# A change to a kernel

A Trainium2 kernel in raw Bass for eight cores. Each change is traced through the code before it is run; then its result is given, and at the end why.

## The inputs

From the reference program:

~~~python
kernel_name = 'mk_seq_postln_d1_jaxref_2048_6e146e'
def setup_inputs(seed: int = 0):
    np.random.seed(seed)
    _w = jnp.asarray
    def _L0_attn_setup():
        import math
        import jax, jax.numpy as jnp
        import numpy as np
        NUM_HEADS = 16
        HEAD_DIM = 128
        key = jax.random.key(seed)
        k_x, k_q, k_k, k_v, k_o = jax.random.split(key, 5)
        H = 2048
        x = jax.random.normal(k_x, (4, 4096, H), dtype=jnp.float32)
        Wq = jax.random.normal(k_q, (H, H), dtype=jnp.float32) * 0.02
        Wk = jax.random.normal(k_k, (H, H), dtype=jnp.float32) * 0.02
        Wv = jax.random.normal(k_v, (H, H), dtype=jnp.float32) * 0.02
        Wo = jax.random.normal(k_o, (H, H), dtype=jnp.float32) * 0.02
        return {'x': x, 'Wq': Wq, 'Wk': Wk, 'Wv': Wv, 'Wo': Wo}
    _L0_attn_in = _L0_attn_setup()
    def _L0_ffn_setup():
        import jax, jax.numpy as jnp
        import numpy as np
        B, S, D_IN, D_OUT, E, R = (4, 2048, 2048, 2048, 8, 16)
        SCALING = 32.0 / 16.0
        key = jax.random.key(seed)
        ks = jax.random.split(key, 7)
        return {'x': jax.random.normal(ks[0], (B, S, D_IN), jnp.float32), 'base_w': jax.random.normal(ks[1], (D_OUT, D_IN), jnp.float32) * 0.02, 'base_b': jax.random.normal(ks[2], (D_OUT,), jnp.float32) * 0.02, 'router_w': jax.random.normal(ks[3], (E, D_IN), jnp.float32) * 0.02, 'router_b': jax.random.normal(ks[4], (E,), jnp.float32) * 0.02, 'lora_A': jax.random.normal(ks[5], (E, D_IN, R), jnp.float32) * 0.02, 'lora_B': jax.random.normal(ks[6], (E, R, D_OUT), jnp.float32) * 0.02}
    _L0_ffn_in = _L0_ffn_setup()
    _d = {
        "L0_attn_x": _L0_attn_in["x"],
        "L0_attn_Wq": _L0_attn_in["Wq"],
        "L0_attn_Wk": _L0_attn_in["Wk"],
        "L0_attn_Wv": _L0_attn_in["Wv"],
        "L0_attn_Wo": _L0_attn_in["Wo"],
        "L0_ffn_base_w": _L0_ffn_in["base_w"],
        "L0_ffn_base_b": _L0_ffn_in["base_b"],
        "L0_ffn_router_w": _L0_ffn_in["router_w"],
        "L0_ffn_router_b": _L0_ffn_in["router_b"],
        "L0_ffn_lora_A": _L0_ffn_in["lora_A"],
        "L0_ffn_lora_B": _L0_ffn_in["lora_B"],
    }
    _x0 = _d["L0_attn_x"]
    _d["L0_attn_x"] = jax.random.normal(jax.random.fold_in(jax.random.key(seed), 1), (1, 8192, 2048), dtype=_x0.dtype)
    del _x0
    return _d
~~~

## The kernel

This version passes the check below. Parts that the changes do not touch are left out, as marked.

~~~python
import math
import contextlib
import numpy as np
import concourse.bass as bass
import concourse.mybir as mybir
from concourse.bass_utils import run_bass_kernel_spmd
F32 = mybir.dt.float32
F32R = mybir.dt.float32r
AF = mybir.ActivationFunctionType
ALU = mybir.AluOpType
AX = mybir.AxisListType
D = 2048
NTOK = 1024
NH = 16
SCALE = 1.0 / math.sqrt(128.0)
NEG_BIG = -1e30
EPS = 1e-5
MQ, MK, MV, MO, MF = range(5)
P1, P2, P5, P6, P3, P7, P4 = range(7)
NPH = 14
NPAIR = 5 * NPH * 4
FIRST_ROWS_EARLY = [(P1, 0), (P1, 1), (P2, 0), (P2, 1), (P5, 0), (P6, 0), (P4, 0), (P5, 1),
                    (P6, 1), (P3, 0), (P3, 1), (P4, 1), (P7, 0), (P7, 1)]
LAST_ROWS_EARLY = [(P1, 0), (P1, 1), (P2, 0), (P2, 1), (P5, 0), (P6, 0), (P4, 0), (P5, 1),
                   (P6, 1), (P4, 1), (P7, 0), (P7, 1), (P3, 0), (P3, 1)]
ORDER = {MQ: FIRST_ROWS_EARLY, MK: FIRST_ROWS_EARLY, MV: FIRST_ROWS_EARLY,
         MO: LAST_ROWS_EARLY, MF: LAST_ROWS_EARLY}
RING = {P1: (0, 0), P2: (1, 0), P5: (0, 1), P6: (1, 1), P4: (1, 0), P3: (1, 1), P7: (1, 1)}
TRAW = {P5: (0, 0), P7: (0, 1)}
SUMMED = (P5, P6, P4, P7)
SHARED = (P1, P2, P3, P7)
BESIDE = {}
# ... lines 33 to 35 left out
for b, (m, ph, u) in enumerate(
        [(MV, 11, 11), (MV, 12, 4), (MV, 12, 7), (MV, 12, 9), (MV, 12, 11),
         (MV, 13, 4), (MV, 13, 7), (MV, 13, 9),
         (MO, 1, 4), (MO, 1, 7), (MO, 1, 9), (MO, 1, 11),
         (MO, 2, 4), (MO, 2, 7), (MO, 2, 9), (MO, 2, 11)]):
    BESIDE.setdefault((m, ph), []).append((u, 2 if u in (7, 11) else 0, "av", b))
for k, (m, ph, u) in enumerate(
        [(MO, 13, 4), (MO, 13, 7), (MO, 13, 9), (MO, 13, 11),
         (MF, 0, 4), (MF, 0, 6), (MF, 0, 8), (MF, 0, 10),
         (MF, 1, 4), (MF, 1, 6), (MF, 1, 8), (MF, 1, 10),
         (MF, 2, 4), (MF, 2, 6), (MF, 2, 9), (MF, 2, 11)]):
    bk = 2 if k in (1, 3, 9, 11, 13, 14) else 0
    BESIDE.setdefault((m, ph), []).append((u, bk, "lt", k))
for n, (ph, u, bk) in enumerate([(0, 7, 2), (0, 9, 3), (0, 11, 2), (0, 13, 3),
                                 (4, 7, 0), (4, 9, 2), (4, 11, 1), (5, 7, 0)]):
# ... lines 51 to 55 left out
WIDTH = {"score": 1, "av": 2, "lt": 2, "lra": 1, "gt": 1}
LT_OF = [(n, 0) for n in range(4)] + [(n, 1) for n in range(4)] + [
    (n, j) for n in range(4, 8) for j in range(2)]
SM_AT = {}
for b in range(8):
    SM_AT[(MV * NPH + b // 2) * 4 + (2 if b % 2 == 0 else 4)] = b
for b, (m, ph, s) in enumerate([(MV, 9, 0), (MV, 9, 2), (MV, 10, 0), (MV, 10, 2),
                                (MO, 0, 0), (MO, 0, 2), (MO, 1, 0), (MO, 1, 2)]):
    SM_AT[(m * NPH + ph) * 4 + s] = 8 + b
SUMS_AT = {}
for n, (m, ph, s) in enumerate([(MO, 12, 1), (MO, 12, 2), (MO, 12, 3), (MO, 13, 0),
                                (MF, 0, 1), (MF, 0, 2), (MF, 1, 0), (MF, 1, 1),
                                (MF, 12, 1), (MF, 12, 2), (MF, 12, 3), (MF, 13, 0)]):
    SUMS_AT[(m * NPH + ph) * 4 + s] = n
AHEAD = {NPAIR - 5: (NPAIR - 4, NPAIR - 3), NPAIR - 4: (NPAIR - 2, NPAIR - 1), NPAIR - 3: (),
         NPAIR - 2: (), NPAIR - 1: ()}
SUMS_AHEAD = {NPAIR - 5: (NPAIR - 3, NPAIR - 2), NPAIR - 4: (NPAIR - 1,), NPAIR - 3: (),
              NPAIR - 2: (), NPAIR - 1: ()}
MORE_SLOTS = (NPAIR - 6, NPAIR - 5, NPAIR - 2, NPAIR - 1)
NWARM = 22
ROW_SCALES = {NPAIR - 5: 8, NPAIR - 4: 9}
LATE_STORE = {(MV, 0): 2, (MV, 3): 3, (MV, 4): 3, (MV, 13): 2}
def build_nc():
    nc = bass.Bass("TRN2", target_bir_lowering=False, dynamic_dma_scratch_size=1024)
    def din(name, shape):
        return nc.dram_tensor(name, shape, F32, kind="ExternalInput").ap()
    d_x = din("xq", [4, 4, 128, 1024])
    d_xr = din("xrows", [NTOK, D])
    d_w = [din(n, [2, 2, 2, 4, 128, 1024]) for n in ("wq", "wk", "wv", "wo", "bw")]
# ... lines 85 to 90 left out
    d_out = nc.dram_tensor("out", [NTOK, D], F32, kind="ExternalOutput").ap()
    d_qk = [nc.dram_tensor(n, [16, 128, 4, 256], F32, kind="Internal").ap()
            for n in ("q_rows", "k_rows")]
    d_v = nc.dram_tensor("v_rows", [NTOK, D], F32, kind="Internal").ap()
    def prod(f):
        return ORDER[f // NPH][f % NPH][0]
    def cols(f):
        return ORDER[f // NPH][f % NPH][1]
    def has_eye(w):
        f, s = w // 4, w % 4
        return (f >= MF * NPH and prod(f) in (P1, P5, P6, P3, P7) and s // 2 == cols(f))
# ... lines 102 to 119 left out
    def s_first(x):
        return groups[x // 4] * 4 + x % 4
    def s_last(x):
        return s_first(x) + (4 if prod(groups[x // 4]) in SHARED else 0)
    def s_group(m, pi, q=0):
        return 4 * group_of[m * NPH + ORDER[m].index((pi, q))]
# ... lines 126 to 133 left out
    for m in range(5):
        o = m * NPH * 4
        for p in range(4):
            for k, t in (("s1", {MQ: 8, MO: 12, MF: 12}.get(m, 4)),
# ... lines 138 to 140 left out
                sum_at.setdefault(o + t + p, []).append((k, m, p))
    def evicted_dve(f):
        return (f // NPH) * 24 + 2 * max(0, f % NPH - 1)
    def zones(m):
        return (0, 1, 2, 3) if m < MV else (0, 1, 2, 2) if m == MV else (0, 3, 2, 1)
    def stored(m, ph):
        if m > MV:
            return []
        za, zb, zc, zd = zones(m)
        return {P2: [(zc, 0, 0)], P3: [(zd, 0, 1)], P7: [(zb, 1, 1), (za, 1, 0)]}.get(
            ORDER[m][ph][0], [])
    def stores_before(z, q, m, ph=0):
        return sum(zz == z and ORDER[mm][pp][1] == q
                   for mm in range(m + 1) for pp in range(NPH) if (mm, pp) < (m, ph) and mm <= MV
                   for zz, _, _ in stored(mm, pp))
    def out_count(kind, m, ph):
        return sum(k == kind for key in BESIDE if key <= (m, ph) for _, _, k, _ in BESIDE[key])
    OUT = {"score": "sc_out", "av": "av_out", "lt": "lt_out", "lra": "lra_out", "gt": "gt_out"}
    with contextlib.ExitStack() as ctx:
        def sbuf(name, cols):
            return ctx.enter_context(nc.sbuf_tensor(name, [128, cols], F32))
        XR = sbuf("XR", 4 * 4096)
        SR = sbuf("SR", 4 * 2048)
        AC = sbuf("AC", 4 * 4096)
        WH = sbuf("WH", 2 * 2048)
        WR = sbuf("WR", 4 * 1024)
        with nc.sbuf_tensor("TW", [128, 4 * 1024], F32) as TW:
            pass
        WX = sbuf("WX", 2 * 2048)
        MISC = sbuf("MISC", 3328)
        I128 = sbuf("I128", 128)
        MSK = sbuf("MSK", 32)
        RB = sbuf("RB", 8)
        EPSV = sbuf("EPSV", 1)
        ST = sbuf("ST", 48)
        SUMS = sbuf("SUMS", 8)
        NEGMU = sbuf("NEGMU", 8)
        SSQ = sbuf("SSQ", 8)
        STD = sbuf("STD", 8)
        RSTD = sbuf("RSTD", 8)
        GS = sbuf("GS", 160)
        LASTS = sbuf("LASTS", 24)
        PARTS = sbuf("PARTS", 20)
        PS = ctx.enter_context(nc.psum_tensor("PS", [128, 4096], F32))
        def xq(m, i, j, p=None):
            b = ((1 - i if m == MF else i) * 2 + j) * 4096
            return XR[:, b:b + 4096] if p is None else XR[:, b + p * 1024:b + (p + 1) * 1024]
        QT, KT, QS = MISC[:, 0:1024], MISC[:, 1024:2048], MISC[:, 2048:3072]
        VT = [MISC[:, 0:1024], MISC[:, 1024:2048]]
        BD = MISC[:, 2048:3072]
        AT = AC[:, 3 * 4096:4 * 4096]
        SC = [AT[:, b * 256:(b + 1) * 256] for b in range(16)]
        PT = [MISC[:, 3072:3328]] + SC[:15]
        XT = [(MISC, TW, TW, MISC, TW, TW, TW, TW)[n][:, o:o + 2048]
              for n, o in enumerate((0, 0, 2048, 0, 0, 2048, 0, 2048))]
        LARW = MISC[:, 0:2176]
        LGM = MISC[:, 2176:2720]
        MIDT = [MISC[:, 2720:3232], MISC[:, 0:512]]
        LB_L0 = AC[:, 4096:4096 + 1024]
        LB_L1E = AC[:, 4096 + 1024:4096 + 2048]
        LB_L1 = xq(MF, 0, 0)[:, 0:1024]
        BIAS = xq(MF, 0, 0)[:, 1024:3072]
        JUNK, JUNK2 = xq(MF, 1, 0)[:, 0:2048], xq(MF, 1, 0)[:, 2048:4096]
        names = (["w_sum", "w_hi", "w_lo", "s1_sum", "s2_sum", "s4_sum", "s3_sum", "s_hi",
                  "s_lo", "mm", "ev_act", "ev_dve", "x12", "x21", "x22", "const_ld",
                  "set_up", "q_ld", "k_ld", "q_arr", "score", "sc_out", "sm_sub", "sm_exp",
                  "at_out", "av_mm", "av_out", "bd_zero", "bd_fill", "ln_sum", "ln_std",
                  "ln_nrm", "lt_mm", "lt_out", "la_ld", "la_diff", "lra_mm", "lra_out",
                  "g_dd", "g_exp", "g_mid", "gt_mm", "gt_out", "lb0_ld", "lb1e_ld", "lb1_ld",
                  "lb_diff", "bias_ld", "last_mm", "part_sum", "part_sq",
                  "next_sum", "next_sq", "last_sum", "last_dev", "last_nb", "act_nrm", "row_nb", "last_nrm", "zeros", "warm", "half_w", "half_x", "half_whi",
                  "half_xhi", "half_wlo", "half_xlo"]
                 + [f"x11_{p}" for p in range(4)] + [f"raw{k}" for k in range(4)]
                 + [f"traw{k}" for k in range(4)] + [f"xt{n}" for n in range(8)]
                 + [f"pst{z}{q}" for z in range(4) for q in range(2)]
                 + ["vt0", "vt1"] + [f"out{k}" for k in range(8)])
        S = {n: ctx.enter_context(nc.semaphore(n)) for n in names}
        block = ctx.enter_context(nc.Block())
        def slot(x, low):
            b = (x % 4) * 2048 + low * 1024
            return SR[:, b:b + 1024]
        def wslot(w, low):
            b = (w % 2) * 2048 + low * 1024
            return (WX if w in MORE_SLOTS else WH)[:, b:b + 1024]
        def ring(w):
            return WR[:, (w % 4) * 1024:(w % 4 + 1) * 1024]
        def tsum(w):
            return TW[:, (w % 4) * 1024:(w % 4 + 1) * 1024]
        def w_source(w):
            return tsum(w) if prod(w // 4) in SUMMED else ring(w)
        def acc(z, q, h=None):
            b = z * 4096 + q * 2048
            return AC[:, b:b + 2048] if h is None else AC[:, b + h * 1024:b + (h + 1) * 1024]
        def rows(n):
            z = 2 * (n // 4 % 2)
            return (AC[:, z * 4096:(z + 2) * 4096]
                    .rearrange("p (a b e) -> p a b e", a=4, b=4)[:, :, n % 4, :])
        def first_token(n):
            return (512, 0, 0, 512)[n // 4] + n % 4 * 128
        def bank(b, n=1):
            return PS[:, b * 512:(b + n) * 512]
        def s_source(x):
            f, p = groups[x // 4], x % 4
            i, j = {P1: (0, 0), P2: (0, 1), P5: (1, 0), P6: (0, 0),
                    P3: (0, 1), P7: (1, 0), P4: (1, 1)}[prod(f)]
            return xq(f // NPH, i, j, p)
        @block.sync
        def _(sync):
            def load_weights(w):
                f, s = w // 4, w % 4
                m, q, pi = f // NPH, cols(f), prod(f)
                if w >= 4:
                    if prod(f - 1) in SUMMED:
                        sync.wait_ge(S["w_sum"], pre[w - 4])
                    else:
                        sync.wait_ge(S["w_lo"], w - 3)
                src = d_w[m][RING[pi][0], RING[pi][1], q, s]
                sync.dma_start(out=ring(w), in_=src).then_inc(S[f"raw{w % 4}"], 16)
                if pi in TRAW:
                    if t_last[w] is not None:
                        sync.wait_ge(S["w_lo"], t_last[w] + 1)
                    if m == MF and pi == P5 and q == 0:
                        sync.wait_ge(S["ln_std"], 8)
                    sync.dma_start(out=tsum(w), in_=d_w[m][TRAW[pi][0], TRAW[pi][1], q, s]
                                   ).then_inc(S[f"traw{w % 4}"], 16)
            def store_quadrants(m, ph):
                q = ORDER[m][ph][1]
                for z, i, l in stored(m, ph):
                    sync.wait_ge(S["ev_dve"], evicted_dve(m * NPH + ph))
                    if m < MV:
                        dst = d_qk[m][i * 8:(i + 1) * 8, :, l * 2 + q, :].rearrange(
# ... lines 272 to 278 left out
                    sync.dma_start(out=dst, in_=src).then_inc(S[f"pst{z}{q}"], 16)
            def load_x(i, j, p, sem):
                sync.dma_start(out=xq(MQ, i, j, p), in_=d_x[i * 2 + j, p]
                               ).then_inc(S[sem], 16)
            def quadrants_stored(m, i):
                for ph in range(NPH):
                    q = ORDER[m][ph][1]
                    for z, ii, _ in stored(m, ph):
                        if ii == i:
                            sync.wait_ge(S[f"pst{z}{q}"], 16 * stores_before(z, q, m, ph + 1))
            def load_q(b):
                if b:
                    sync.wait_ge(S["q_arr"], b)
                if b % 8 == 0:
                    quadrants_stored(MQ, b // 8)
                sync.dma_start(out=QT.rearrange("p (g t) -> p g t", g=4),
                               in_=d_qk[MQ][b]).then_inc(S["q_ld"], 16)
            def load_k(b):
                if b:
                    sync.wait_ge(S["score"], b)
                if b % 8 == 0:
                    quadrants_stored(MK, b // 8)
                sync.dma_start(out=KT.rearrange("p (g t) -> p g t", g=4),
                               in_=d_qk[MK][b]).then_inc(S["k_ld"], 16)
            def load_v(b):
                if b >= 2:
                    sync.wait_ge(S["av_mm"], b - 1)
                else:
                    sync.wait_ge(S["score"], 16)
                if b % 8 < 2:
                    quadrants_stored(MV, b // 8)
                sync.dma_start(out=VT[b % 2].rearrange("p (u d) -> p u d", u=8),
                               in_=d_v[b * 64:(b + 1) * 64, :].rearrange(
                                   "(u t) (g d) -> (t g) u d", u=8, g=16),
                               ).then_inc(S[f"vt{b % 2}"], 16)
            def load_xrows(n):
                if n in (1, 2):
                    sync.wait_ge(S["w_lo"], (MO * NPH + 12) * 4)
                if n == 0:
                    sync.wait_ge(S["av_mm"], 16)
                if n >= 3:
                    sync.wait_ge(S["ln_std"], {3: 1, 4: 2, 5: 3, 6: 5, 7: 6}[n])
                sync.dma_start(out=XT[n], in_=d_xr[first_token(n):first_token(n) + 128, :]
                               ).then_inc(S[f"xt{n}"], 16)
            def store_rows(n):
                sync.wait_ge(S["act_nrm"], n - 7)
                sync.dma_start(out=d_out[first_token(n):first_token(n) + 128, :].rearrange(
                    "p (a e) -> p a e", a=4), in_=rows(n)).then_inc(S[f"out{n - 8}"], 16)
            for h, sw, sx in ((0, "half_w", "half_x"), (1, "raw0", "x11_0")):
                c = slice(h * 512, h * 512 + 512)
                sync.dma_start(out=ring(0)[:, c], in_=d_w[MQ][0, 0, 0, 0][:, c]
                               ).then_inc(S[sw], 16)
                sync.dma_start(out=xq(MQ, 0, 0)[:, c], in_=d_x[0, 0][:, c]).then_inc(S[sx], 16)
            for w in range(1, 4):
                load_weights(w)
                load_x(0, 0, w, f"x11_{w}")
            for t in range(NPAIR):
                f, s = t // 4, t % 4
                m, ph = f // NPH, f % NPH
                if t + 4 < NPAIR:
                    load_weights(t + 4)
                if t == 0:
# ... lines 341 to 343 left out
                if t < 2:
                    load_x(0, 1, 2 * t, "x12")
                    load_x(0, 1, 2 * t + 1, "x12")
                elif t < 6:
# ... lines 348 to 385 left out
                if m == MO and (ph, s) == (13, 2):
                    sync.wait_ge(S["ln_std"], 4)
                    sync.dma_start(out=LARW, in_=d_larw[:]).then_inc(S["la_ld"], 16)
                if m == MF and (ph, s) == (1, 1):
                    sync.wait_ge(S["lt_mm"], 8)
                    sync.dma_start(out=LB_L0, in_=d_lb[:, 0:1024]).then_inc(S["lb0_ld"], 16)
                    sync.dma_start(out=LB_L1E, in_=d_lb[:, 1024:2048]).then_inc(S["lb1e_ld"], 16)
                if m == MF and (ph, s) == (9, 3):
                    sync.wait_ge(S["s3_sum"], (MF + 1) * 4)
                    sync.wait_ge(S["s_lo"], s_group(MF, P6, 1) + 4)
                    sync.dma_start(out=LB_L1, in_=d_lb[:, 1024:2048]).then_inc(S["lb1_ld"], 16)
                    sync.dma_start(out=BIAS, in_=d_bb[:]).then_inc(S["bias_ld"], 16)
                if m == MF and ph == 13 and s in (1, 2):
                    store_rows(8 + s - 1)
            for k, (n, a, w) in enumerate([(12, 0, 2), (12, 2, 2), (13, 0, 2), (13, 2, 2),
                                           (14, 0, 2), (14, 2, 2), (15, 0, 1), (15, 1, 1)]):
                if (n, a) in ((13, 0), (14, 0)):
                    store_rows(10 if n == 13 else 11)
                sync.wait_ge(S["ln_nrm"], 9 + k)
                sync.dma_start(out=d_out[first_token(n):first_token(n) + 128,
                                         a * 512:(a + w) * 512].rearrange(
                    "p (a e) -> p a e", a=w), in_=rows(n)[:, a:a + w, :]
                    ).then_inc(S[f"out{n - 8}"], 16)
            for n in range(8):
                sync.wait_ge(S[f"out{n}"], 16 if n < 4 else 32 if n < 7 else 64)
        @block.tensor
        def _(pe):
# ... lines 413 to 431 left out
            def scores(b, bk):
                pe.wait_ge(S["q_arr"], b + 1)
                pe.wait_ge(S["k_ld"], 16 * (b + 1))
                kv = KT.rearrange("p (g t h) -> p t g h", g=4, h=4)
                for u in range(8):
                    for d in range(4):
                        o, t = bk * 512 + u * 32, 8 * u + 2 * d
                        inst = pe.matmul(PS[32 * d:32 * d + 32, o:o + 32],
                                         QS[:, 16 * t:16 * t + 32], kv[:, t:t + 2],
                                         start=(u == 0), stop=(u == 7))
                inst.then_inc(S["score"], 1)
            def attend(b, bk):
                pe.wait_ge(S[f"vt{b % 2}"], 16 * (b // 2 + 1))
                pe.wait_ge(S["bd_fill"], b + 1)
                for u in range(8):
                    inst = pe.matmul(PS[:, bk * 512 + u * 128:bk * 512 + (u + 1) * 128],
                                     VT[b % 2][:, u * 128:(u + 1) * 128],
                                     BD[:, u * 128:(u + 1) * 128],
                                     start=(u % 4 == 0), stop=(u % 4 == 3))
                inst.then_inc(S["av_mm"], 1)
            def to_features(k, bk):
                n, j = LT_OF[k]
                pe.wait_ge(S["ln_nrm"], n + 1)
                pe.wait_ge(S["const_ld"], 48)
                for kc in range(8):
                    a, e = (8 * j + kc) // 4, kc % 4
                    inst = pe.matmul(PS[:, bk * 512 + kc * 128:bk * 512 + (kc + 1) * 128],
                                     rows(n)[:, a, e * 128:(e + 1) * 128], I128[:],
                                     is_transpose=True, start=(e == 0), stop=(e == 3))
                inst.then_inc(S["lt_mm"], 1)
# ... lines 462 to 475 left out
            def mid_transposed(i, bk):
                pe.wait_ge(S["g_mid"], i + 1)
                for tb in range(4):
                    inst = pe.matmul(bank(bk)[:, tb * 128:(tb + 1) * 128],
                                     LGM[:, tb * 136:tb * 136 + 128], I128[:],
                                     is_transpose=True, start=(tb == 0), stop=(tb == 3))
                inst.then_inc(S["gt_mm"], 1)
# ... lines 483 to 500 left out
            def beside(m, ph, u):
                for k, (uu, bk, kind, n) in enumerate(BESIDE.get((m, ph), ())):
# ... lines 503 to 507 left out
                    else:
                        pe.wait_ge(S["ev_dve"],
                                   evicted_dve(f)
                                   - (1 if bk + WIDTH[kind] <= 2 and f >= MV * NPH else 0))
# ... lines 512 to 522 left out
            for t in range(NPAIR):
                f, s = t // 4, t % 4
                m, ph = f // NPH, f % NPH
                if s == 0 and f >= 2:
                    if prod(f - 2) == P1:
                        pe.wait_ge(S["ev_act"], ((f - 2) // NPH) * 2 + cols(f - 2) + 1)
                    else:
                        pe.wait_ge(S["ev_dve"], evicted_dve(f - 2))
                    for kind in OUT:
                        n = out_count(kind, (f - 1) // NPH, (f - 1) % NPH)
# ... lines 533 to 565 left out
        def _(act):
# ... lines 567 to 579 left out
            def split_high(x):
                f, p = groups[x // 4], x % 4
                m, pi = f // NPH, prod(f)
                if pi == P1:
                    if m <= MV:
                        act.wait_ge(S[f"x11_{p}"], 16 * (m + 1))
                    elif m == MO:
                        act.wait_ge(S["av_out"], 8)
# ... lines 588 to 603 left out
            def keep_first(f):
# ... lines 605 to 616 left out
                else:
                    act.copy(out=acc(z, q), in_=src).then_inc(S["ev_act"], 1)
            def arrange_q(b):
                act.wait_ge(S["q_ld"], 16 * (b + 1))
                if b:
                    act.wait_ge(S["score"], b)
                act.copy(out=QS.rearrange("p (t g h) -> p g t h", g=4, h=4),
                         in_=QT.rearrange("p (g t h) -> p g t h", g=4, h=4),
                         ).then_inc(S["q_arr"], 1)
            def take_scores(b, bk):
                act.wait_ge(S["score"], b + 1)
                act.copy(out=SC[b], in_=bank(bk)[:, 0:256]).then_inc(S["sc_out"], 1)
            def exponential(b):
                act.wait_ge(S["sm_sub"], b + 1)
                act.activation(out=SC[b], in_=SC[b], func=AF.Exp,
                               scale=SCALE).then_inc(S["sm_exp"], 1)
            def fill(b):
                act.wait_ge(S["at_out"], b + 1)
                if b:
                    act.wait_ge(S["av_mm"], b)
                else:
                    act.wait_ge(S["bd_zero"], 1)
                a3 = PT[b].rearrange("p (u c) -> p u c", u=8)
                b3 = BD.rearrange("p (u c) -> p u c", u=8)
                for d in range(4):
                    r = slice(32 * d, 32 * d + 32)
                    inst = act.copy(out=b3[r, :, 32 * d:32 * d + 32], in_=a3[r])
                inst.then_inc(S["bd_fill"], 1)
# ... lines 645 to 655 left out
                             "p (h t) -> p h t", h=16)[:, :, o:o + 64],
                         in_=bank(bk, 2).rearrange("p (t h) -> p h t", h=16),
                         ).then_inc(S["av_out"], 1)
            def deviations(n):
                act.wait_ge(S["ln_sum"], n + 1)
                c = n % 8
                junk = XT[n] if n < 8 else JUNK
                act.activation(out=junk.rearrange("p (a e) -> p a e", a=4), in_=rows(n),
                               func=AF.Square, bias=NEGMU[:, c:c + 1],
                               accum_out=SSQ[:, c:c + 1])
                act.drain()
                act.activation(out=STD[:, c:c + 1], in_=SSQ[:, c:c + 1], func=AF.Sqrt,
                               scale=1.0 / D, bias=EPSV[:]).then_inc(S["ln_std"], 1)
            def part_squares(n, a):
                i = n - 12
                if n == 12 and a == 0:
                    act.wait_ge(S["s_lo"], s_group(MF, P7) + 4)
                act.wait_ge(S["part_sum"] if a == 0 else S["next_sum"], i + 1)
                act.drain()
                c = n % 8
                w = 2 if a == 0 else 1
                act.activation(out=JUNK2[:, a * 512:(a + w) * 512].rearrange(
                                   "p (a e) -> p a e", a=w),
                               in_=rows(n)[:, a:a + w, :], func=AF.Square,
                               bias=PARTS[:, 4 + i:5 + i],
                               accum_out=PARTS[:, 8 + 2 * i + a // 2:9 + 2 * i + a // 2]
                               ).then_inc(S["part_sq" if a == 0 else "next_sq"], 1)
            def last_deviations(n):
                c, i = n % 8, n - 12
                act.wait_ge(S["last_sum"], 2 * i + 1)
                act.drain()
                act.activation(out=JUNK2[:, 1536:2048], in_=rows(n)[:, 3, :], func=AF.Square,
                               bias=PARTS[:, 4 + i:5 + i], accum_out=LASTS[:, 4 + i:5 + i])
                act.drain()
                act.wait_ge(S["last_sum"], 2 * i + 2)
                act.activation(out=STD[:, c:c + 1], in_=LASTS[:, 4 + i:5 + i], func=AF.Sqrt,
                               scale=1.0 / D, bias=LASTS[:, 8 + i:9 + i]
                               ).then_inc(S["last_dev"], 1)
            def scale_rows(n):
                c = n % 8
                act.wait_ge(S["row_nb"], n - 7)
                act.activation(out=rows(n), in_=rows(n), func=AF.Identity,
                               scale=RSTD[:, c:c + 1], bias=NEGMU[:, c:c + 1]
                               ).then_inc(S["act_nrm"], 1)
            def last_scale():
                act.wait_ge(S["last_nb"], 1)
                for a in (2, 3):
                    r = rows(15)[:, a, :]
                    act.activation(out=r, in_=r, func=AF.Identity, scale=RSTD[:, 7:8],
                                   bias=PARTS[:, 19:20]).then_inc(S["last_nrm"], 1)
                for a in (2, 3):
                    act.wait_ge(S["last_nrm"], a - 1)
                    act.dma_start(out=d_out[first_token(15):first_token(15) + 128,
                                            a * 512:(a + 1) * 512], in_=rows(15)[:, a, :]
                                  ).then_inc(S["out7"], 16)
            def take_features(k, bk):
                n, j = LT_OF[k]
                act.wait_ge(S["lt_mm"], k + 1)
                if k == 0:
                    act.wait_ge(S["s_lo"], s_group(MO, P7) + 4)
                if k == 8:
                    act.wait_ge(S["s_lo"], s_group(MO, P3) + 4)
                tb, o = n % 4, (8192 if n < 4 else 0) + j * 4096
                act.copy(out=XR[:, o:o + 4096].rearrange(
                             "p (k t) -> p k t", k=8)[:, :, tb * 128:(tb + 1) * 128],
                         in_=bank(bk, 2).rearrange("p (k t) -> p k t", k=8),
                         ).then_inc(S["lt_out"], 1)
            def take_low_rank(n, bk):
                act.wait_ge(S["lra_mm"], n + 1)
                if n == 4:
                    act.wait_ge(S["gt_mm"], 1)
                tb = n % 4
                act.copy(out=LGM[:, tb * 136:(tb + 1) * 136],
                         in_=bank(bk)[:, 0:136]).then_inc(S["lra_out"], 1)
            def gate_exponential(i):
                act.wait_ge(S["g_dd"], i + 1)
                act.activation(out=GS[:, 140:144], in_=GS[:, 136:140],
                               func=AF.Exp).then_inc(S["g_exp"], 1)
            def take_mid(i, bk):
                act.wait_ge(S["gt_mm"], i + 1)
                act.copy(out=MIDT[i], in_=bank(bk)).then_inc(S["gt_out"], 1)
            act.wait_ge(S["set_up"], 1)
            act.copy(out=STD[:, 0:1], in_=EPSV[:])
            act.wait_ge(S["half_w"], 16)
            act.copy(out=wslot(0, 0)[:, 0:512].bitcast(F32R), in_=ring(0)[:, 0:512]
                     ).then_inc(S["half_whi"], 1)
            act.wait_ge(S["half_x"], 16)
            act.copy(out=slot(0, 0)[:, 0:512].bitcast(F32R), in_=xq(MQ, 0, 0)[:, 0:512]
                     ).then_inc(S["half_xhi"], 1)
            act.wait_ge(S["raw0"], 16)
            act.copy(out=wslot(0, 0)[:, 512:1024].bitcast(F32R), in_=ring(0)[:, 512:1024]
                     ).then_inc(S["w_hi"], 1)
            act.wait_ge(S["x11_0"], 16)
            act.copy(out=slot(0, 0)[:, 512:1024].bitcast(F32R), in_=xq(MQ, 0, 0)[:, 512:1024]
                     ).then_inc(S["s_hi"], 1)
            for t in range(-1, NPAIR):
# ... lines 752 to 786 left out
                    gate_exponential(0 if ph == 1 else 1)
                if m == MF and (ph, s) in ((10, 2), (10, 3), (11, 2), (11, 3)):
                    part_squares(10 + s + 2 * (ph - 10), 0)
                if t == NPAIR - 3:
                    for n in range(12, 16):
                        part_squares(n, 2)
            last_deviations(12)
            scale_rows(10)
            last_deviations(13)
            scale_rows(11)
            last_deviations(14)
            last_deviations(15)
            last_scale()
        @block.gpsimd
        def _(pool):
            pool.wait_ge(S["score"], 16)
            pool.memset(BD, 0.0).then_inc(S["bd_zero"], 1)
        @block.vector
        def _(dve):
# ... lines 806 to 825 left out
            def weight_low(w):
                dve.wait_ge(S["w_hi"], w + 1)
                dve.tensor_sub(wslot(w, 1).bitcast(F32R), w_source(w),
                               wslot(w, 0).bitcast(F32R)).then_inc(S["w_lo"], 1)
            def evict(f, h):
# ... lines 831 to 837 left out
                def add(to, of):
                    a, b = acc(to, q, h), acc(of, q, h)
                    if m < MV:
                        a = a.rearrange("p (t h) -> p t h", h=4)
                        b = b.rearrange("p (t h) -> p t h", h=4)
                    return dve.tensor_tensor(a, ps, b, op=ALU.add)
                def free(z):
                    n = stores_before(z, q, m, f % NPH)
                    if n:
                        dve.wait_ge(S[f"pst{z}{q}"], 16 * n)
                    if m == MO and z == zb:
                        dve.wait_ge(S["bd_fill"], 16)
                    if m == MF:
                        dve.wait_ge(S["lt_mm"], 16)
# ... lines 852 to 868 left out
                else:
# ... lines 870 to 872 left out
                    inst = add(za, za)
                inst.then_inc(S["ev_dve"], 1)
            def sum_of(k, m, p):
                if k == "s1":
# ... lines 877 to 901 left out
            def split_low(x):
                dve.wait_ge(S["s_hi"], x + 1)
                dve.tensor_sub(slot(x, 1).bitcast(F32R), s_source(x),
                               slot(x, 0).bitcast(F32R)).then_inc(S["s_lo"], 1)
            def softmax_in(b):
                s3 = SC[b].rearrange("p (u c) -> p u c", u=8)
                mx = ST[:, 0:8]
                dve.wait_ge(S["sc_out"], b + 1)
                dve.tensor_tensor(s3, s3, MSK[:].unsqueeze(1).broadcast_to((128, 8, 32)),
                                  op=ALU.add)
                dve.drain()
                dve.reduce_max(mx, s3, axis=AX.X)
                dve.drain()
                dve.tensor_tensor(s3, s3, mx.unsqueeze(2).broadcast_to((128, 8, 32)),
                                  op=ALU.subtract).then_inc(S["sm_sub"], 1)
            def softmax_out(b):
                s3 = SC[b].rearrange("p (u c) -> p u c", u=8)
                sm, rc = ST[:, 16:24], ST[:, 32:40]
                dve.wait_ge(S["sm_exp"], b + 1)
                dve.reduce_sum(sm, s3, axis=AX.X)
                dve.drain()
                dve.reciprocal(rc, sm)
                dve.drain()
                dve.tensor_tensor(s3, s3, rc.unsqueeze(2).broadcast_to((128, 8, 32)),
                                  op=ALU.mult)
                dve.drain()
                dve.transpose(PT[b], SC[b]).then_inc(S["at_out"], 1)
            def row_sums(n):
                m, c = (MO if n < 8 else MF), n % 8
                if n < 8:
                    add = XT[n]
                    dve.wait_ge(S[f"xt{n}"], 16)
                else:
                    add = BIAS
                    dve.wait_ge(S["bias_ld"], 16)
                r = rows(n)
                dve.wait_ge(S["ev_dve"], evicted_dve(m * NPH + (11, 13)[n // 4 % 2]))
                dve.scalar_tensor_tensor(r, r, 1.0, add.rearrange("p (a e) -> p a e", a=4),
                                         op0=ALU.mult, op1=ALU.add,
                                         accum_out=SUMS[:, c:c + 1])
                dve.drain()
                dve.tensor_scalar(NEGMU[:, c:c + 1], SUMS[:, c:c + 1], -1.0 / D, None,
                                  op0=ALU.mult).then_inc(S["ln_sum"], 1)
            def part_sums(n):
                i = n - 12
                r = rows(n)[:, 0:2, :]
                dve.wait_ge(S["bias_ld"], 16)
                dve.scalar_tensor_tensor(r, r, 1.0, BIAS[:, 0:1024].rearrange(
                    "p (a e) -> p a e", a=2), op0=ALU.mult, op1=ALU.add,
                    accum_out=PARTS[:, i:i + 1])
                dve.drain()
                dve.tensor_scalar(PARTS[:, 4 + i:5 + i], PARTS[:, i:i + 1], -1.0 / 1024, None,
                                  op0=ALU.mult).then_inc(S["part_sum"], 1)
            def next_sums(n):
                i = n - 12
                r = rows(n)[:, 2, :]
                dve.wait_ge(S["ev_dve"], evicted_dve(MF * NPH + 12))
                dve.scalar_tensor_tensor(r, r, 1.0, BIAS[:, 1024:1536], op0=ALU.mult,
                                         op1=ALU.add, accum_out=PARTS[:, 16 + i:17 + i]
                                         ).then_inc(S["next_sum"], 1)
            def last_sums(n):
                i = n - 12
                r = rows(n)[:, 3, :]
                dve.wait_ge(S["last_mm"], i + 1)
                dve.scalar_tensor_tensor(r, bank(4 + i), 1.0, r, op0=ALU.mult, op1=ALU.add,
                                         accum_out=LASTS[:, i:i + 1]).then_inc(S["last_sum"], 1)
                dve.drain()
                mu, d, nd = (LASTS[:, k + i:k + i + 1] for k in (12, 16, 20))
                off, neg = LASTS[:, 8 + i:9 + i], PARTS[:, 4 + i:5 + i]
                dve.tensor_scalar(mu, PARTS[:, i:i + 1], LASTS[:, i:i + 1], -1.0 / D,
                                  op0=ALU.add, op1=ALU.mult)
                dve.drain()
                dve.tensor_tensor(d, mu, neg, op=ALU.subtract)
                dve.tensor_tensor(nd, neg, mu, op=ALU.subtract)
                dve.drain()
                dve.scalar_tensor_tensor(off, d, nd, off, op0=ALU.mult,
                                         op1=ALU.add).then_inc(S["last_sum"], 1)
            def parts_together(n):
                i = n - 12
                dve.wait_ge(S["part_sq"], i + 1)
                dve.wait_ge(S["next_sq"], i + 1)
                dve.tensor_tensor(PARTS[:, i:i + 1], PARTS[:, i:i + 1], PARTS[:, 16 + i:17 + i],
                                  op=ALU.add)
                dve.tensor_tensor(PARTS[:, 8 + 2 * i:9 + 2 * i], PARTS[:, 8 + 2 * i:9 + 2 * i],
                                  PARTS[:, 9 + 2 * i:10 + 2 * i], op=ALU.add)
                dve.drain()
                dve.tensor_scalar(LASTS[:, 8 + i:9 + i], PARTS[:, 8 + 2 * i:9 + 2 * i], 1.0 / D,
                                  EPS, op0=ALU.mult, op1=ALU.add)
                dve.drain()
            def row_factors(n):
                c = n % 8
                dve.wait_ge(S["ln_std"], n + 1)
                dve.reciprocal(RSTD[:, c:c + 1], STD[:, c:c + 1])
                dve.drain()
                dve.tensor_tensor(NEGMU[:, c:c + 1], NEGMU[:, c:c + 1], RSTD[:, c:c + 1],
                                  op=ALU.mult).then_inc(S["row_nb"], 1)
            def last_normalise(n):
                c, i = n % 8, n - 12
                dve.wait_ge(S["last_dev"], i + 1)
                dve.reciprocal(RSTD[:, c:c + 1], STD[:, c:c + 1])
                dve.drain()
                if n == 15:
                    dve.tensor_tensor(PARTS[:, 19:20], LASTS[:, 15:16], RSTD[:, 7:8],
                                      op=ALU.mult).then_inc(S["last_nb"], 1)
                for a in ((0, 2) if n < 15 else (0, 1)):
                    r = rows(n)[:, a:a + (2 if n < 15 else 1), :]
                    dve.tensor_scalar(r, r, LASTS[:, 12 + i:13 + i], RSTD[:, c:c + 1],
                                      op0=ALU.add, op1=ALU.mult).then_inc(S["ln_nrm"], 1)
            def normalise(n):
                c = n % 8
                r = rows(n)
                dve.wait_ge(S["ln_std"], n + 1)
                dve.reciprocal(RSTD[:, c:c + 1], STD[:, c:c + 1])
                dve.drain()
                dve.tensor_scalar(r, r, NEGMU[:, c:c + 1], RSTD[:, c:c + 1], op0=ALU.add,
                                  op1=ALU.mult).then_inc(S["ln_nrm"], 1)
            def g4(a):
                return GS[:, a:a + 32].rearrange("p (b e) -> p b e", b=4)
            def wide(v):
                return v.unsqueeze(2).broadcast_to((128, 4, 8))
# ... lines 1022 to 1039 left out
            def gates_out(i):
# ... lines 1041 to 1059 left out
                dve.tensor_tensor(mid, mid, l2.unsqueeze(3).broadcast_to((128, 4, 8, 16)),
                                  op=ALU.mult).then_inc(S["g_mid"], 1)
            dve.memset(wslot(1, 1)[:, 0:512], 0.0).then_inc(S["zeros"], 1)
            dve.memset(EPSV[:], EPS).then_inc(S["set_up"], 1)
            dve.wait_ge(S["half_whi"], 1)
            dve.tensor_sub(wslot(0, 1)[:, 0:512].bitcast(F32R), ring(0)[:, 0:512],
# ... lines 1066 to 1075 left out
            for t in range(-2, NPAIR):
# ... lines 1077 to 1131 left out
                    dve.wait_ge(S["mm"], (MF * NPH + 4) * 4)
                    dve.wait_ge(S["lb1e_ld"], 16)
                    dve.tensor_tensor(LB_L0, LB_L0, LB_L1E,
                                      op=ALU.subtract).then_inc(S["lb_diff"], 1)
                if m == MF and (ph, s) in ((10, 2), (10, 3), (11, 2), (11, 3)):
                    part_sums(10 + s + 2 * (ph - 10))
                if m == MF and (ph, s) == (11, 1):
                    u4 = acc(3, 1).rearrange("p (b e) -> p b e", b=4)
                    dve.tensor_tensor(u4, u4, BIAS[:, 1536:2048].unsqueeze(1)
                                      .broadcast_to((128, 4, 512)), op=ALU.add)
                    dve.drain()
                    dve.memset(BIAS[:, 1536:2048], 0.0)
            for n in range(12, 16):
                parts_together(n)
                last_sums(n)
                last_normalise(n)
    return nc
def _tiled_weight(w):
    wt = np.asarray(w, np.float32).T
    return np.ascontiguousarray(
        wt.reshape(2, 4, 2, 128, 2, 2, 512).transpose(0, 4, 5, 1, 3, 2, 6)
        .reshape(2, 2, 2, 4, 128, 1024))
# ... lines 1154 to 1186 left out
def kernel(**inputs):
    n_cores = 8
    nc = build_nc()
    in_maps = _prep_inputs(n_cores=n_cores, **inputs)
    res = run_bass_kernel_spmd(nc, in_maps, core_ids=list(range(n_cores)))
    out = np.concatenate([r["out"] for r in res.results], axis=0)
    return out.reshape(1, n_cores * NTOK, D)
~~~

## The check

Each version is built for the chip and then run in the instruction-level simulator with its race detector on. The run must end, and the outputs must be finite and agree with the reference within bounds. A version can fail by a data race, a semaphore race, a deadlock, NaN or inf, wrong values, a read of memory that it has not written, or a refusal by the build. The simulator fills memory that was never written with NaN and refuses most reads of bytes that still belong to an earlier tile.

## Change 1, to the kernel above

~~~diff
--- before.py
+++ after.py
@@ -60,7 +60,7 @@
 for b in range(8):
     SM_AT[(MV * NPH + b // 2) * 4 + (2 if b % 2 == 0 else 4)] = b
 for b, (m, ph, s) in enumerate([(MV, 9, 0), (MV, 9, 2), (MV, 10, 0), (MV, 10, 2),
-                                (MO, 0, 0), (MO, 0, 2), (MO, 1, 0), (MO, 1, 2)]):
+                                (MO, 0, 2), (MO, 1, 0), (MO, 1, 2), (MO, 2, 0)]):
     SM_AT[(m * NPH + ph) * 4 + s] = 8 + b
 SUMS_AT = {}
 for n, (m, ph, s) in enumerate([(MO, 12, 1), (MO, 12, 2), (MO, 12, 3), (MO, 13, 0),
@@ -73,7 +73,7 @@
               NPAIR - 2: (), NPAIR - 1: ()}
 MORE_SLOTS = (NPAIR - 6, NPAIR - 5, NPAIR - 2, NPAIR - 1)
 NWARM = 22
-ROW_SCALES = {NPAIR - 5: 8, NPAIR - 4: 9}
+ROW_SCALES = {NPAIR - 6: 8, NPAIR - 5: 9, NPAIR - 4: 10}
 LATE_STORE = {(MV, 0): 2, (MV, 3): 3, (MV, 4): 3, (MV, 13): 2}
 def build_nc():
     nc = bass.Bass("TRN2", target_bir_lowering=False, dynamic_dma_scratch_size=1024)
@@ -179,6 +179,7 @@
         STD = sbuf("STD", 8)
         RSTD = sbuf("RSTD", 8)
         GS = sbuf("GS", 160)
+        QUARTERS, MEANS = GS[:, 0:96], GS[:, 96:104]
         LASTS = sbuf("LASTS", 24)
         PARTS = sbuf("PARTS", 20)
         PS = ctx.enter_context(nc.psum_tensor("PS", [128, 4096], F32))
@@ -200,7 +201,7 @@
         LB_L1E = AC[:, 4096 + 1024:4096 + 2048]
         LB_L1 = xq(MF, 0, 0)[:, 0:1024]
         BIAS = xq(MF, 0, 0)[:, 1024:3072]
-        JUNK, JUNK2 = xq(MF, 1, 0)[:, 0:2048], xq(MF, 1, 0)[:, 2048:4096]
+        JUNK2 = xq(MF, 1, 0)[:, 2048:4096]
         names = (["w_sum", "w_hi", "w_lo", "s1_sum", "s2_sum", "s4_sum", "s3_sum", "s_hi",
                   "s_lo", "mm", "ev_act", "ev_dve", "x12", "x21", "x22", "const_ld",
                   "set_up", "q_ld", "k_ld", "q_arr", "score", "sc_out", "sm_sub", "sm_exp",
@@ -324,14 +325,12 @@
                 sync.wait_ge(S["act_nrm"], n - 7)
                 sync.dma_start(out=d_out[first_token(n):first_token(n) + 128, :].rearrange(
                     "p (a e) -> p a e", a=4), in_=rows(n)).then_inc(S[f"out{n - 8}"], 16)
-            for h, sw, sx in ((0, "half_w", "half_x"), (1, "raw0", "x11_0")):
+            for h, sw in ((0, "half_w"), (1, "raw0")):
                 c = slice(h * 512, h * 512 + 512)
                 sync.dma_start(out=ring(0)[:, c], in_=d_w[MQ][0, 0, 0, 0][:, c]
                                ).then_inc(S[sw], 16)
-                sync.dma_start(out=xq(MQ, 0, 0)[:, c], in_=d_x[0, 0][:, c]).then_inc(S[sx], 16)
             for w in range(1, 4):
                 load_weights(w)
-                load_x(0, 0, w, f"x11_{w}")
             for t in range(NPAIR):
                 f, s = t // 4, t % 4
                 m, ph = f // NPH, f % NPH
@@ -395,12 +394,12 @@
                     sync.wait_ge(S["s_lo"], s_group(MF, P6, 1) + 4)
                     sync.dma_start(out=LB_L1, in_=d_lb[:, 1024:2048]).then_inc(S["lb1_ld"], 16)
                     sync.dma_start(out=BIAS, in_=d_bb[:]).then_inc(S["bias_ld"], 16)
-                if m == MF and ph == 13 and s in (1, 2):
-                    store_rows(8 + s - 1)
+                if t in ROW_SCALES:
+                    store_rows(ROW_SCALES[t])
+                if t == NPAIR - 1:
+                    store_rows(11)
             for k, (n, a, w) in enumerate([(12, 0, 2), (12, 2, 2), (13, 0, 2), (13, 2, 2),
                                            (14, 0, 2), (14, 2, 2), (15, 0, 1), (15, 1, 1)]):
-                if (n, a) in ((13, 0), (14, 0)):
-                    store_rows(10 if n == 13 else 11)
                 sync.wait_ge(S["ln_nrm"], 9 + k)
                 sync.dma_start(out=d_out[first_token(n):first_token(n) + 128,
                                          a * 512:(a + w) * 512].rearrange(
@@ -659,8 +658,11 @@
             def deviations(n):
                 act.wait_ge(S["ln_sum"], n + 1)
                 c = n % 8
-                junk = XT[n] if n < 8 else JUNK
-                act.activation(out=junk.rearrange("p (a e) -> p a e", a=4), in_=rows(n),
+                if n >= 8:
+                    act.activation(out=STD[:, c:c + 1], in_=MEANS[:, 2 * c + 1:2 * c + 2],
+                                   func=AF.Sqrt, bias=EPSV[:]).then_inc(S["ln_std"], 1)
+                    return
+                act.activation(out=XT[n].rearrange("p (a e) -> p a e", a=4), in_=rows(n),
                                func=AF.Square, bias=NEGMU[:, c:c + 1],
                                accum_out=SSQ[:, c:c + 1])
                 act.drain()
@@ -734,6 +736,12 @@
             def take_mid(i, bk):
                 act.wait_ge(S["gt_mm"], i + 1)
                 act.copy(out=MIDT[i], in_=bank(bk)).then_inc(S["gt_out"], 1)
+            act.dma_start(out=xq(MQ, 0, 0)[:, 0:512], in_=d_x[0, 0][:, 0:512]
+                          ).then_inc(S["half_x"], 16)
+            act.dma_start(out=xq(MQ, 0, 0)[:, 512:1024], in_=d_x[0, 0][:, 512:1024]
+                          ).then_inc(S["x11_0"], 16)
+            for p in range(1, 4):
+                act.dma_start(out=xq(MQ, 0, 0, p), in_=d_x[0, p]).then_inc(S[f"x11_{p}"], 16)
             act.wait_ge(S["set_up"], 1)
             act.copy(out=STD[:, 0:1], in_=EPSV[:])
             act.wait_ge(S["half_w"], 16)
@@ -790,10 +798,9 @@
                 if t == NPAIR - 3:
                     for n in range(12, 16):
                         part_squares(n, 2)
+            scale_rows(11)
             last_deviations(12)
-            scale_rows(10)
             last_deviations(13)
-            scale_rows(11)
             last_deviations(14)
             last_deviations(15)
             last_scale()
@@ -928,13 +935,17 @@
                 dve.transpose(PT[b], SC[b]).then_inc(S["at_out"], 1)
             def row_sums(n):
                 m, c = (MO if n < 8 else MF), n % 8
-                if n < 8:
-                    add = XT[n]
-                    dve.wait_ge(S[f"xt{n}"], 16)
-                else:
-                    add = BIAS
-                    dve.wait_ge(S["bias_ld"], 16)
                 r = rows(n)
+                if n >= 8:
+                    for a in range(4):
+                        o = c * 24 + a * 6
+                        dve.bn_stats(QUARTERS[:, o:o + 6], r[:, a, :])
+                    dve.drain()
+                    dve.bn_aggr(MEANS[:, 2 * c:2 * c + 2], QUARTERS[:, c * 24:c * 24 + 24]
+                                ).then_inc(S["ln_sum"], 1)
+                    return
+                add = XT[n]
+                dve.wait_ge(S[f"xt{n}"], 16)
                 dve.wait_ge(S["ev_dve"], evicted_dve(m * NPH + (11, 13)[n // 4 % 2]))
                 dve.scalar_tensor_tensor(r, r, 1.0, add.rearrange("p (a e) -> p a e", a=4),
                                          op0=ALU.mult, op1=ALU.add,
@@ -956,8 +967,8 @@
                 i = n - 12
                 r = rows(n)[:, 2, :]
                 dve.wait_ge(S["ev_dve"], evicted_dve(MF * NPH + 12))
-                dve.scalar_tensor_tensor(r, r, 1.0, BIAS[:, 1024:1536], op0=ALU.mult,
-                                         op1=ALU.add, accum_out=PARTS[:, 16 + i:17 + i]
+                dve.scalar_tensor_tensor(r, r, 1.0, r, op0=ALU.mult, op1=ALU.max,
+                                         accum_out=PARTS[:, 16 + i:17 + i]
                                          ).then_inc(S["next_sum"], 1)
             def last_sums(n):
                 i = n - 12
@@ -993,8 +1004,9 @@
                 dve.wait_ge(S["ln_std"], n + 1)
                 dve.reciprocal(RSTD[:, c:c + 1], STD[:, c:c + 1])
                 dve.drain()
-                dve.tensor_tensor(NEGMU[:, c:c + 1], NEGMU[:, c:c + 1], RSTD[:, c:c + 1],
-                                  op=ALU.mult).then_inc(S["row_nb"], 1)
+                dve.scalar_tensor_tensor(NEGMU[:, c:c + 1], MEANS[:, 2 * c:2 * c + 1], -1.0,
+                                         RSTD[:, c:c + 1], op0=ALU.mult, op1=ALU.mult
+                                         ).then_inc(S["row_nb"], 1)
             def last_normalise(n):
                 c, i = n % 8, n - 12
                 dve.wait_ge(S["last_dev"], i + 1)
@@ -1135,12 +1147,13 @@
                                       op=ALU.subtract).then_inc(S["lb_diff"], 1)
                 if m == MF and (ph, s) in ((10, 2), (10, 3), (11, 2), (11, 3)):
                     part_sums(10 + s + 2 * (ph - 10))
-                if m == MF and (ph, s) == (11, 1):
-                    u4 = acc(3, 1).rearrange("p (b e) -> p b e", b=4)
-                    dve.tensor_tensor(u4, u4, BIAS[:, 1536:2048].unsqueeze(1)
-                                      .broadcast_to((128, 4, 512)), op=ALU.add)
-                    dve.drain()
-                    dve.memset(BIAS[:, 1536:2048], 0.0)
+                for at, z, q, k in (((10, 1), 0, 0, 0), ((10, 2), 3, 0, 2), ((10, 3), 3, 1, 3),
+                                    ((11, 2), 0, 1, 1)):
+                    if m == MF and (ph, s) == at:
+                        dve.wait_ge(S["bias_ld"], 16)
+                        u = acc(z, q).rearrange("p (b e) -> p b e", b=4)
+                        dve.tensor_tensor(u, u, BIAS[:, k * 512:(k + 1) * 512].unsqueeze(1)
+                                          .broadcast_to((128, 4, 512)), op=ALU.add)
             for n in range(12, 16):
                 parts_together(n)
                 last_sums(n)
~~~

### Trace

1. Hunks in order.
 - `SM_AT`: softmax blocks 12 to 15 move two steps later, block 15 to (MO,2,0).
 - `ROW_SCALES`: {274:8, 275:9, 276:10}, with NPAIR = 280.
 - `QUARTERS`/`MEANS`: views of GS, columns 0:96 and 96:104.
 - `JUNK` removed.
 - First x tiles move from the sync queue to the ACT queue (`half_x`, `x11_0..3`).
 - `store_rows` moves to the `ROW_SCALES` steps and t = 279.
 - `deviations`, `row_sums` and `row_factors` for rows 8 to 11 use `bn_stats`/`bn_aggr`, without the `ev_dve` wait.
 - `scale_rows(11)` goes first in the ACT tail; `scale_rows(10)` leaves it.
 - `next_sums` no longer adds bias.
 - The bias goes into four accumulators at (10,1), (10,2), (10,3), (11,2).

2. Softmax times. The last four attends are `(MO, 2, 4), (MO, 2, 7), (MO, 2, 9), (MO, 2, 11)`. Block 12 is now subtracted at (MO,0,2), 13 at (1,0), 14 at (1,2), 15 at (2,0). `attend(15)` needs `bd_fill` 16, hence `at_out` 16. Is block 15 too late? Unit 11 is in the third quarter of phase 2, so the softmax begins two steps before it. The eviction's `dve.wait_ge(S["bd_fill"], 16)` guards zone zb = 3; P5, the first product that could start that zone, is phase 4. The dispatch of `exponential`, `softmax_out` and `fill` is left out, so their exact offsets cannot be checked; no printed line forms a cycle.

3. First loads. `act.dma_start` for `half_x` and `x11_0` precedes every ACT wait, so neither load is held up. Totals are unchanged: one 16 on `half_x` and one on each `x11_p`. ACT waits `half_x` 16 before copying columns 0:512 and `x11_0` 16 before 512:1024. Columns 512:1024 land on a different semaphore, so neither wait can be met by the other transfer. ACT is an HWDGE queue, legal for a plain load. The later reload of `x11_p` is in left-out lines; it overwrites tiles whose readers had to finish.

4. GS reuse. For n = 8..11, c = 0..3; `o = c * 24 + a * 6` ends at 72 + 18 + 6 = 96. `MEANS[:, 2*c:2*c+2]` ends at 104. Both fit in 160 and do not overlap. The gates use GS for the low-rank path early in MF; the writes here begin at (12,1), t = 273. Each `bn_stats` reads 512 SBUF elements and writes six values; `bn_aggr` reads 24 after a `drain`.

5. Arithmetic for rows 8 to 11. Four equal quarters give mean and variance. `deviations` computes Sqrt(variance + EPS) with no 1/D scale, correct for a variance. `row_factors` forms mean × -1 × RSTD, and `scale_rows` applies RSTD·x plus that bias. `ln_sum` rises by one per row, as before. `MEANS` is written before `ln_sum`; ACT waits on it, and DVE waits `ln_std`, so both readers are ordered. The removed `SSQ` and `JUNK` uses have no printed reader left for these rows.

6. Bias coverage. `rows(n)` for 8..11 maps a = 0..3 to acc(0,0), acc(0,1), acc(1,0), acc(1,1); for 12..15 to acc(2,0), acc(2,1), acc(3,0), acc(3,1). The new additions put blocks 0 and 1 in zone 0, and 2 and 3 in zone 3. `part_sums` adds blocks 0 and 1 to zone 2. What gives zone 1 its bias? The old version added block 3 only to acc(3,1), zeroed `BIAS[:, 1536:2048]`, and still had rows 8 to 11 right, so P7's eviction must carry acc(3,1) into acc(1,1). The same routine at q = 0 carries acc(3,0) into acc(1,0). All eight quarters get their bias once.

7. Times of the additions. P7,0 is phase 10 and P7,1 is phase 11; an eviction cannot finish before its phase's matmuls. acc(3,0) is changed at (10,2), acc(3,1) at (10,3), both in or before the producing phase. acc(0,1) is changed at (11,2), in P7,1's own phase. The exact eviction step is left out, but in-place addition to zone 0 commutes with it.

8. Vector ordering of the additions. The Trainium skill's vector-engine page says consecutive operations on that engine do not make a read after write safe. Is each addition followed by a drain before its eviction? The one at (10,1) is followed by the drain in `part_sums(12)` at (10,2); (10,2) by `part_sums(13)`; (10,3) by `part_sums(14)`; (11,2) by `part_sums(15)` at (11,3). Phase 11 evicts after that. The old memset, which needed its own drain, is gone.

9. The removed `ev_dve` wait. `row_sums(8)` at (12,1) reads what phase 11's eviction wrote. The old wait for `evicted_dve(MF*NPH+11)` stood here in DVE's own order, so both halves are already issued before it. Issue is not completion, and no printed drain lies between that eviction and the first `bn_stats`. Row 8 lies in half 0, whose additions precede those of half 1. Intervening instructions sit in left-out lines. Rows 9 to 11 are covered by the drain in the preceding `row_sums`. This remains a possible race for row 8 only, neither closed nor shown.

10. `bias_ld` at (10,1). The sync queue issues it at (9,3) after `s3_sum` and `s_lo` waits for earlier work. DVE formerly waited at (10,2), one step later. A cycle would need the last `s3_sum` or `s_lo` increment that it waits for to fall in that one step; those lines are left out.

11. Stores and scales. Sync at 274 loads weight 278, then waits `act_nrm` 1; at 275 it loads 279, then waits 2; at 276 it waits 3; at 279 it waits 4. ACT's scale of row 8 at 274 precedes any use of weight 279, which belongs to `AHEAD[276]`. `scale_rows(11)` opens the tail and needs no later sync work. `out0..3` reach 16 each and `out7` reaches 64. `row_factors` calls are in left-out lines; ACT at 274 waits `row_nb` 1, so a call placed later would block it. Row sums at 273 to 276 fit a factor one step behind.

12. `next_sums`: max(r·1, r) returns r, and acc(3,0) already holds block 2. `accum_out` must be a sum for the mean to be right. Whether the accumulator follows op1 is not stated by the Trainium skill; a maximum there would shift the mean slightly.

13. Weighing. Values, counts and bytes agree wherever lines are printed. The riskiest new access is the first `bn_stats` of row 8 without its `ev_dve` wait; program order after the eviction supports it, but no printed line proves completion. Next come the hidden `row_factors` placement and the accumulator under max. None is certain, so a pass is forecast with moderate confidence.

Verdict before the run: it passes the check (chance of passing: 66 in 100).

### Result

The version failed with a data race.

~~~text
RaceCondition: Single-core race (core 0)
READ(AC) without proper synchronization with prior op WRITE(AC) which is DVE instruction #1094, but this READ is only synchronized with DVE instructions through #1091.
Prior Instruction I-13856 : DVE TensorTensor out=[dt.float32@AC_set+2048:[[16384, 128], [1, 1024]]] in=[dt.float32@PS_set+2048:[[4096, 128], [1, 1024]], dt.float32@AC_set+2048:[[16384, 128], [1, 1024]]] op=AluOpType.add  update:S[ev_dve]++1
Current Instruction I-13869 : DVE BNStats out=[dt.float32@GS_set+6:[[160, 128], [1, 6]]] in=[dt.float32@AC_set+2048:[[16384, 128], [1, 512]]] 
~~~

## Trying a fix

Step 9 names this fault. `BNStats` writing GS+6 is `row_sums(8)`, a = 1, reading AC+2048; DVE #1094 is the half-0 eviction into `acc(0, 1)`, while the read is ordered only through #1091. Restoring the removed wait, `ev_dve` at 4·24 + 2·10 = 116, covers both halves.

~~~diff
--- before.py
+++ after.py
@@ -938,4 +938,5 @@
                 r = rows(n)
                 if n >= 8:
+                    dve.wait_ge(S["ev_dve"], evicted_dve(m * NPH + 11))
                     for a in range(4):
                         o = c * 24 + a * 6
~~~

The count 116 is reached only when both halves of phase 11 have completed, so every quarter of rows 8 to 11 is ordered before its `bn_stats`. The passing kernel waited for the same count at the same step, so no new deadlock is expected. What remains is later code that the stopped run had not reached: the accumulator beside `ALU.max` in `next_sums`, and the `row_factors` calls in left-out lines. Chance of passing: 85 in 100.

The patched version passed the check.

The run confirms that the wait for 116 on `ev_dve` removes the reported race, and that no later fault fails the check, though the patched version was not run on a chip. The patch cures the fault: it adds a true completion wait before the reads. It gives up only the dropped wait. `bn_stats`, the early return and the new bias additions stay. No other printed place needs mending, but no run tested the other hunks alone.

## Why change 1 failed

Program order on the Vector engine does not order a read after a write, as the Trainium skill's VectorE page also says. Before the change, the `ev_dve` wait stood in `row_sums` ahead of the first access to the row, for all rows alike. The early return left that line in place but out of reach for rows 8 to 11.

Chip harm is unclear. That page measured stale reads between consecutive DVE operations and found that one intervening operation removed them. Here at least the a = 0 `bn_stats` stands between the pair, but a measurement is no guarantee; not run on a chip.

The trace in hindsight. Step 9 reached the right place and the right row, then left the pair "neither closed nor shown", and step 13 still forecast a pass because "program order after the eviction supports it". The slip was to let an unproven order count towards a pass. Step 8 had already stated that consecutive DVE operations do not make a read after write safe. Step 13 also named the wrong read: the first `bn_stats` of row 8, a = 0, reads `acc(0, 0)`, which phase 11 with q = 1 does not write; the reported read is the second, a = 1.

The printed code pointed to it, though the lines between the eviction and the reads are left out. In its printed lines `evict` signals completion only through `then_inc(S["ev_dve"], 1)`. In the new branch `dve.drain()` comes after the four `bn_stats`, too late for them. The drain in `part_sums(15)` at (11,3), which step 8 used, comes before the eviction by step 8's own words.

Step 12's doubt about `accum_out` under max did not make the check fail: the patched version keeps those lines and passed. The hidden `row_factors` placement also drew no failure there.

To carry over. When a branch with an early return is added to a Vector-engine helper, list the waits below the return and check that each new read still has a completion wait or drain after the last write of its bytes; program order on that engine does not replace one.
